# A change to a kernel

A Trainium2 kernel in raw Bass. Each change is traced through the code before it is run; then its result is given, and at the end why.

## The inputs

From the reference program:

~~~python
kernel_name = 'mk_prb_d2_jaxref_r8_552ec3'
~~~

The reference program's inputs, by name, type and shape:

~~~text
L0_attn_x: float32 [2, 1024, 256]
L0_attn_w_qkv: float32 [3072, 256]
L0_attn_w_out: float32 [256, 2048]
L0_attn_q_norm_w: float32 [64]
L0_attn_k_norm_w: float32 [64]
L0_ffn_wq_gate: int32 [704, 256]
L0_ffn_s_gate: float32 [704]
L0_ffn_wq_up: int32 [704, 256]
L0_ffn_s_up: float32 [704]
L0_ffn_wq_down: int32 [256, 704]
L0_ffn_s_down: float32 [256]
L1_attn_ln_w: float32 [256]
L1_attn_ln_b: float32 [256]
L1_attn_W_in: float32 [256, 768]
L1_attn_W_out: float32 [256, 256]
L1_ffn_W_r: float32 [256, 1]
L1_ffn_b_r: float32 [1]
L1_ffn_W1: float32 [256, 1024]
L1_ffn_b1: float32 [1024]
L1_ffn_W2: float32 [1024, 256]
L1_ffn_b2: float32 [256]
L1_ffn_position_ids: int32 [4, 512]
L1_ffn_cache_position: int32 [512]
~~~

## The kernel

This version passes the check below. Parts that the changes do not touch are left out, as marked.

~~~python
from contextlib import ExitStack
import concourse.bass as bass
from concourse import mybir
F32 = mybir.dt.float32
F16 = mybir.dt.float16
BF16 = mybir.dt.bfloat16
I32 = mybir.dt.int32
ALU = mybir.AluOpType
ACT = mybir.ActivationFunctionType
AX = mybir.AxisListType
P = 128
B, S, D = 2, 1024, 256
NT = B * S // P
NI = S // P
KC = D // P
HQ, HKV, HD, WIN = 32, 8, 64, 64
G = HKV
REP = HQ // HKV
# ... lines 19 to 27 left out
H1, D1, ROT1 = 16, 16, 8
W1C = 3 * D // 2
CT = 2 * HD + 2 * ROT1
ITEMS = B * H1
CGR = 32
VW = D1 + 1
HB = 64
KS = 3 * D1
BIG = 32768.0
LAG_X = 4
# ... lines 38 to 45 stand in the diff
FAR = 1000.0
LAG_A = 8
LAG_N = 9
LAG_T = 10
# ... lines 50 to 53 left out
class Tile:
    def __init__(self, m, c):
        self.m, self.c = m, c
        self.par = c % 2
        self.n = c if m is None else m * 2 + c
        self.i = c // 2 if m is None else m + c // 2
        self.ok = m is not None or 0 <= c < NT
    def back(self, k):
        return Tile(self.m, self.c - k)
    def at(self, lag, g):
        s = g - lag
        return self.back(-(s // G)), s % G
def done(t, g, back=0):
    return t.n * G + (g + 1 - back)
def wait(eng, sem, count):
    if isinstance(count, int) and count <= 0:
        return
    eng.wait_ge(sem, count)
# ... lines 72 to 84 left out
def build(nc, x, w_qkv, w_o, q_w, k_w, w_gate, w_up, s_gate, s_up, w_down, s_down, ln_w, ln_b, w_in, w_r,
          pos_table, masks, eye, w_out1, b_r, w1, b1, w2, b2, before, fold, slots, out):
    with ExitStack() as ctx:
        idf = ctx.enter_context(nc.sbuf_tensor("idf", [P, P], F32))
        xn2_all = ctx.enter_context(nc.sbuf_tensor("xn2_all", [P, NT, D + 1], F32))
        qkv1_all = ctx.enter_context(nc.sbuf_tensor("qkv1_all", [P, ITEMS * NI * (2 * D1 + VW)], F32))
# ... lines 91 to 93 left out
def layer0(nc, whole, idf, xn2_all, qkv1_all, x, w_qkv, w_o, q_w, k_w, w_gate, w_up, s_gate, s_up, w_down, s_down,
           ln_w, ln_b, w_in, w_r, pos_table, masks, eye, out):
    with ExitStack() as ctx:
        def sb(name, shape, dt=F32):
            return ctx.enter_context(nc.sbuf_tensor(name, shape, dt))
        def ps(name, shape, dt=F32):
            return ctx.enter_context(nc.psum_tensor(name, shape, dt))
        def sem(name):
            return whole.enter_context(nc.semaphore(name))
# ... lines 103 to 119 left out
        idh = sb("idh", [P, P], F16)
# ... lines 121 to 146 left out
        qt = sb("qt", [P, 2, REP, P], F16)
# ... lines 148 to 174 left out
        sc = ps("sc", [P, 2, REP, WIN])
# ... lines 176 to 182 left out
        ld = [sem(f"ld{j}") for j in range(6)]
# ... lines 184 to 190 left out
        s_ = {n: sem(n) for n in names}
        xa_ld = [sem(f"xa_ld{j}") for j in range(2)]
        xc_ld = [sem(f"xc_ld{j}") for j in range(2)]
        tab_ld = [sem(f"tab_ld{j}") for j in range(2)]
        tabr_ld = [sem(f"tabr_ld{j}") for j in range(2)]
        vca = [sem(f"v_carried{j}") for j in range(G)]
        vnw = [sem(f"v_placed{j}") for j in range(G)]
        x1_st = [sem(f"x1_stored{j}") for j in range(2)]
        xs_st = [sem(f"xs_stored{j}") for j in range(2)]
        qs_st = sem("qk_stored")
# ... lines 201 to 294 left out
        def _(act):
            def ev(dst, src, scale=1.0):
                return act.activation(dst, src, ACT.Copy, scale=scale)
# ... lines 298 to 506 left out
        def _(pool):
# ... lines 508 to 517 left out
            def slot(T, g):
# ... lines 519 to 533 left out
                if t.ok:
# ... lines 535 to 538 left out
                    pool.tensor_tensor(t1[:, b, :, :], t1[:, b, :, :], rm[:, b, :].unsqueeze(2).broadcast_to([P, NH, HD]),
                                       ALU.mult).then_inc(s_["pool_v"], 1)
# ... lines 541 to 543 left out
                if g == 6 and T.ok:
                    pool.wait_ge(tab_ld[T.par], T.i * 16 + 16)
                    wait(pool, s_["dve_A"], done(T.back(2), G - 1))
# ... lines 547 to 558 left out
                if g == 4 and t.ok:
                    pool.wait_ge(s_["dve_xa"], t.n + 1)
                    pool.tensor_tensor(xl1[:, :], xl1[:, :], lnw[:, :], ALU.mult).then_inc(s_["pool_lw"], 1)
                    pool.wait_ge(s_["pool_lw"], t.n + 1)
                    pool.tensor_tensor(xl1[:, :], xl1[:, :], lnb[:, :], ALU.add).then_inc(s_["pool_xa"], 1)
                t = T.back(4)
                if g == 2 and t.ok:
# ... lines 566 to 570 left out
                    pool.tensor_tensor(r1[:, :, :], heads, tabr[:, t.par, 0:ROT1].unsqueeze(1).broadcast_to(
                        [P, 2 * H1, ROT1]), ALU.mult).then_inc(s_["pool_r1"], 1)
                    pool.tensor_tensor(r2[:, :, :].rearrange("p h (c a) -> p h c a", a=2), swapped,
                                       tabr[:, t.par, ROT1:2 * ROT1].rearrange("p (c a) -> p c a", a=2).unsqueeze(1)
                                       .broadcast_to([P, 2 * H1, ROT1 // 2, 2]), ALU.mult).then_inc(s_["pool_r2"], 1)
                    pool.wait_ge(s_["pool_r1"], t.n + 1)
                    pool.wait_ge(s_["pool_r2"], t.n + 1)
                    pool.tensor_tensor(heads, r1[:, :, :], r2[:, :, :], ALU.add).then_inc(s_["pool_rope"], 1)
            steps(pool, slot)
        @block.tensor
        def _(pe):
# ... lines 582 to 585 left out
            def slot(T, g):
                t, k = T.at(LAG_A, g)
                if t.ok:
                    if k == 0:
                        pe.wait_ge(s_["dve_xl"], t.n + 1)
                    back = 1 if k >= 5 else 2
                    if k == 0:
                        back = 1
                    if k == 1:
                        back = 2
                        wait(pe, s_["act_l1"], (t.n - 2) * 2)
                    wait(pe, s_["act_A"], done(t, k, back))
                    wait(pe, s_["dve_A"], done(t, k, back))
# ... lines 599 to 663 left out
                if g == 4 and T.ok:
                    pe.wait_ge(s_["dve_xn"], T.n + 1)
                    t = T.back(1)
                    wait(pe, s_["act_A"], done(t, 3)) if t.ok else None
                    wait(pe, s_["dve_A"], done(t, 3)) if t.ok else None
                    for c in range(KC):
                        ins = pe.transpose(EXTRA[:, c * P:(c + 1) * P], xn[:, c * P:(c + 1) * P], idf[:, :])
                    ins.then_inc(s_["pe_lnt"], 1)
                t = T.back(3)
                if g == 5 and t.ok:
# ... lines 674 to 676 left out
                    elif T.back(1).ok:
                        pe.wait_ge(s_["act_A"], done(T.back(1), 3))
                        pe.wait_ge(s_["dve_A"], done(T.back(1), 3))
                    wait(pe, s_["act_l1"], t.n * 2)
                    for c in range(KC):
                        ins = pe.transpose(EXTRA[:, c * P:(c + 1) * P], xl1[:, c * P:(c + 1) * P], idf[:, :])
                    ins.then_inc(s_["pe_xat"], 1)
                if g in (6, 7) and t.ok:
                    h = g - 6
                    if h == 0:
                        pe.wait_ge(s_["act_xat"], t.n + 1)
                    wait(pe, s_["act_l1"], t.n * 2 + h)
                    for c in range(KC):
                        ins = pe.matmul(EXTRA[:, 0:W1C], xt1[:, c, :], win[:, c, h * W1C:(h + 1) * W1C],
# ... lines 691 to 706 stand in the diff
    for c in range(SLOTS):
# ... lines 708 to 726 stand in the diff
        def ps(name, shape, dt=F32):
            return ctx.enter_context(nc.psum_tensor("l1_" + name, shape, dt))
        def sem(name):
            return ctx.enter_context(nc.semaphore("l1_" + name))
        n_qk = ITEMS * NI * 2 * D1
        qk1 = qkv1_all[:, 0:n_qk].rearrange("p (n i e) -> p n i e", n=ITEMS, i=NI)
        vv1 = qkv1_all[:, n_qk:].rearrange("p (n i e) -> p n i e", n=ITEMS, i=NI)
        idh = sb("idh", [P, P], F16)
        ctxn = sb("ctxn", [P, NI, B * D])
        wt1 = sb("wt1", [P, KC, DFF])
        bt1 = sb("bt1", [P, DFF // P])
        wt2 = sb("wt2", [P, DFF // P, D])
        bt2 = sb("bt2", [P, D])
        wou = sb("wou", [P, KC, D])
        brt = sb("brt", [P, 1])
        bef = sb("bef", [P, P])
        ones = sb("ones", [P, P])
        iot = sb("iot", [P, CAP])
# ... lines 745 to 751 stand in the diff
        sel = sb("sel", [P, B, NI])
# ... lines 753 to 760 stand in the diff
        blk = sb("blk", [P, D])
        spread = sb("spread", [P, NI, P])
        x1s = sb("x1s", [P, NT, D])
        nq = sb("nq", [P, 2, 2, NI, 2, HB], F16)
        qt = sb("qt", [P, 4, S], F16)
        kt = sb("kt", [P, 4, S], F16)
        mxv = sb("mxv", [P, 2, NI])
# ... lines 768 to 812 stand in the diff
                row = HB * (t % 2) + KS
                sp.wait_ge(s_["act_sc"], SC["M", t] + 1)
# ... lines 815 to 823 stand in the diff
        def _(act):
# ... lines 825 to 842 stand in the diff
                    y = c - LAG_E
                    if item(y):
# ... lines 845 to 858 stand in the diff
                        act.wait_ge(s_["pe_sc"], k + 1)
                        for r in range(2):
                            wait(act, mr_st[t % 2][r], t // 2 * 16)
# ... lines 862 to 887 stand in the diff
                if k == 0:
                    dve.wait_ge(row_st, 16 * B)
                else:
                    dve.wait_ge(s_["m_copy"], k)
                dve.max(top[:, k, :], rest).then_inc(s_["m_top"], 1)
                dve.wait_ge(s_["m_top"], k + 1)
                if k < CAP // 8 - 1:
                    dve.match_replace(wrest[:, k % 2, :], top[:, k, :], rest, NEVER).then_inc(s_["m_copy"], 1)
                else:
                    dve.tensor_copy(thr_r[:, :], top[:, k, 7:8].broadcast_to([B, P])).then_inc(s_["mod_dve"], 1)
# ... lines 898 to 917 stand in the diff
                    dve.tensor_tensor(hot_b, iot[:, :].unsqueeze(1).unsqueeze(1).broadcast_to([P, B, NI, CAP]),
                                      pos[:, :, :].unsqueeze(3).broadcast_to([P, B, NI, CAP]),
                                      ALU.is_equal).then_inc(s_["mod_dve"], 1)
                    dve.wait_ge(s_["mod_dve"], MOD["hot"])
# ... lines 922 to 936 stand in the diff
                    if item(x):
                        k = ("X", x, u)
# ... lines 939 to 965 stand in the diff
                        ).then_inc(s_["set_pool1"], 1)
            pool.wait_ge(s_["set_pool1"], 1)
            for a in range(2):
                ins = pool.memset(nq[:, a, 1, :, :, KS:KS + 2].rearrange("p i h e -> p (i h) e"), BIG)
            ins.then_inc(s_["set_pool1"], 1)
            pool.wait_ge(s_["set_pool1"], 2)
            for c in range(SLOTS):
                t = c - LAG_M
                if item(t):
                    b = t % 2
                    pool.wait_ge(s_["dve_mx"], MX["X", t, NI - 1] + 1)
                    if t >= 2:
                        pool.wait_ge(s_["pe_sc"], SC["M", t - 2] + 1)
                    pool.tensor_scalar(mxs[:, b, :], mxv[:, b, :], -1.0 / BIG, None, ALU.mult).then_inc(s_["pool_neg"], 1)
                    pool.wait_ge(s_["pool_neg"], t + 1)
                    pool.tensor_copy(mhl[:, b, 0, :], mxs[:, b, :]).then_inc(s_["pool_mhi"], 1)
                    pool.wait_ge(s_["pool_mhi"], t + 1)
                    pool.tensor_tensor(mhl[:, b, 1, :], mxs[:, b, :], mhl[:, b, 0, :], ALU.subtract
                                       ).then_inc(s_["pool_mh"], 1)
# ... lines 985 to 991 stand in the diff
                    q_lo, k_lo = nq[:, b, 0, :, h, D1:2 * D1], nq[:, b, 1, :, h, 2 * D1:3 * D1]
                    pool.tensor_copy(q_hi, q.unsqueeze(2).broadcast_to([P, NI, 2, D1]))
                    pool.tensor_copy(k_hi, k.unsqueeze(2).broadcast_to([P, NI, 2, D1])).then_inc(s_["pool_hi"], 1)
# ... lines 995 to 1058 stand in the diff
                    for h in range(2):
# ... lines 1060 to 1066 stand in the diff
                        if item(y):
                            r, k = HB * (y % 2), SC["E", y, u, h]
# ... lines 1069 to 1094 stand in the diff
                        k = SC["M", t]
                        pe.wait_ge(s_["pool_mh"], t + 1)
# ... lines 1097 to 1134 stand in the diff
    a = {k: np.asarray(v) for k, v in inputs.items()}
    c = np.ascontiguousarray
    x = a["L0_attn_x"].reshape(B, S // P, P, D).transpose(1, 0, 2, 3).reshape(B * S, D)
    w = a["L0_attn_w_qkv"]
# ... lines 1139 to 1143 left out
    w1 = a["L1_attn_W_in"].reshape(D, 3, H1, D1).transpose(0, 2, 1, 3)
# ... lines 1145 to 1163 left out
def constants():
# ... lines 1165 to 1168 left out
        return np.arange(S, dtype=f)[:, None] * inv[None, :]
# ... lines 1170 to 1178 left out
    before = np.triu(np.ones((P, P), f), 1)
    fold = np.zeros((2, 2, CGR, 2, D1 + 1), f)
    for half in range(2):
# ... lines 1182 to 1199 left out
~~~

## The check

Each version is built for the chip and then run in the instruction-level simulator with its race detector on. The run must end, and the outputs must be finite and agree with the reference within bounds. A version can fail by a data race, a semaphore race, a deadlock, NaN or inf, wrong values, a read of memory that it has not written, or a refusal by the build. The simulator fills memory that was never written with NaN and refuses most reads of bytes that still belong to an earlier tile.

## Change 1, to the kernel above

~~~diff
--- before.py
+++ after.py
@@ -38,8 +38,9 @@
 LAG_M = 5
 LAG_E = 7
 LAG_C = 8
+LAG_F = 9
 SLOTS = ITEMS + LAG_C
-TAIL = ITEMS + LAG_X
+SLOT_O = 26
 DFF = 4 * D
 CAP = S // 16
 NEVER = -3.0e38
@@ -691,16 +692,23 @@
                                         start=(c == 0), stop=(c == KC - 1))
                     ins.then_inc(s_["pe_l1"], 1)
             steps(pe, slot)
+PIECES = {0: ((1, 2, 1),), 1: ((1, 3, 0), (1, 3, 1)), 4: ((0, 0, 0), (0, 0, 1)), 5: ((0, 1, 0),), 6: ((0, 1, 1),),
+          7: ((0, 2, 0),)}
+def fold_at(c, u):
+    t = c - LAG_F if u == 2 else ITEMS - 1
+    return t if 0 <= t < ITEMS - 1 and u == 2 or (c, u) == (SLOTS - 1, 4) else None
 def score_units():
     order = []
     for c in range(SLOTS):
         for u in range(NI):
             if 0 <= c - LAG_E < ITEMS:
                 order += [("E", c - LAG_E, u, h) for h in range(2)]
-            if u == 2 and 0 <= c - 2 < ITEMS:
-                order.append(("T", c - 2))
+            if u in (0, 6) and 0 <= c - 2 < ITEMS:
+                order.append(("T", c - 2, u // 6))
             if u == 4 and 0 <= c - LAG_M < ITEMS:
                 order.append(("M", c - LAG_M))
+            if u == 7 and 0 <= c - SLOT_O < NI:
+                order.append(("C", c - SLOT_O))
     return {unit: k for k, unit in enumerate(order)}
 def max_units():
     order = []
@@ -708,19 +716,15 @@
         for u in range(NI):
             if 0 <= c - LAG_X < ITEMS:
                 order.append(("X", c - LAG_X, u))
-            if u == 5 and 0 <= c - LAG_C < ITEMS:
-                order.append(("F", c - LAG_C))
-    where, before, last = {}, {}, {0: 0, 1: 0}
-    for k, unit in enumerate(order):
-        late = unit[0] == "F" and unit[1] >= TAIL - LAG_C
-        where[unit] = 0 if late else k % 2
-        before[unit] = last[where[unit]]
-        last[where[unit]] = k + 1
-    return {unit: k for k, unit in enumerate(order)}, where, before, last
+            if fold_at(c, u) is not None:
+                order.append(("F", fold_at(c, u)))
+            if u == 3 and 0 <= c - SLOT_O - 1 < NI:
+                order.append(("Y", c - SLOT_O - 1))
+    return {unit: k for k, unit in enumerate(order)}
 def layer1(nc, idf, xn2_all, qkv1_all, w_out1, b_r, w1, b1, w2, b2, before, fold, slots, out):
     SC = score_units()
-    MX, MX_SLOT, MX_FREE, MX_LAST = max_units()
-    NSC = 3
+    MX = max_units()
+    NSC, NPR = 3, 6
     with ExitStack() as ctx:
         def sb(name, shape, dt=F32):
             return ctx.enter_context(nc.sbuf_tensor("l1_" + name, shape, dt))
@@ -745,7 +749,8 @@
         wcol = sb("wcol", [P, B, NI])
         wts = sb("wts", [B * NI, P])
         wrow = sb("wrow", [B, S])
-        wrest = sb("wrest", [B, 2, S])
+        big = sb("big", [P, 2, S])
+        wrest = big[0:B, :, :]
         top = sb("top", [B, CAP // 8, 8])
         thr_r = sb("thr_r", [B, P])
         thr = sb("thr", [P, B])
@@ -753,8 +758,7 @@
         fac = sb("fac", [P, B, NI])
         off = sb("off", [P, B, NI])
         pos = sb("pos", [P, B, NI])
-        hot = sb("hot", [P, NI, B, CAP])
-        hotw = sb("hotw", [P, NI, B, CAP])
+        hot, hotw = (big[:, j, :].rearrange("p (i b c) -> p i b c", i=NI, b=B) for j in range(2))
         xg = sb("xg", [P, D])
         xgt = sb("xgt", [P, KC, P])
         hid = sb("hid", [P, DFF // P, P])
@@ -768,45 +772,46 @@
         mxs = sb("mxs", [P, 2, NI])
         mhl = sb("mhl", [P, 2, 2, NI], F16)
         mrow = sb("mrow", [2 * NI, 2, P], F16)
-        prob = sb("prob", [P, 4, S])
-        acs = sb("acs", [P, S // 2])
+        prob = sb("prob", [P, NPR, S])
+        acs = sb("acs", [P, 2, S // 2])
         fol = sb("fol", [P, 2 * VW])
         rcs = sb("rcs", [P, 4, 2])
         ctt = sb("ctt", [P, 2, KC, P])
         ysb = sb("ysb", [P, 4, D])
+        xf = sb("xf", [P, 2, D])
         mx = ps("mx", [P, 2, S])
         sc = ps("sc1", [P, NSC, S // 2])
         acc = ps("acc", [P, S // 2])
         sch = [sc[:, j, :].bitcast(F16) for j in range(NSC)]
-        mod_a, mod_b = mx[:, 1, 0:512], mx[:, 1, 512:1024]
-        ld_w, ld_x1, ld_br = sem("ld_w"), sem("ld_x1"), sem("ld_br")
-        N_W = 8
-        MOD = {n: k + 1 for order in ("wt thrt pos spr xg xgt hid blk", "xgs xgts hids",
-                                      "w wts thr thrs sel off idx hot hotw sprs blks") for k, n in enumerate(order.split())}
+        ld_s, ld_w, ld_x1, ld_br = sem("ld_s"), sem("ld_w"), sem("ld_x1"), sem("ld_br")
+        MOD = {n: k + 1 for order in ("wt thrt pos spr0 spr1 xg xgt hid0 hid1 blk",
+                                      "spr0s spr1s xgs xgts hid0s hid1s",
+                                      "w wts thr thrs sel off idx hot hotw blks") for k, n in enumerate(order.split())}
         names = ("mod_pe mod_act mod_dve m_copy m_top m_fac set_dve1 set_pool1 "
                  "pool_hi pool_split pool_neg pool_mhi pool_mh "
                  "pe_sc act_sc pe_mx dve_mx pe_pv act_acc dve_or "
-                 "pe_ct act_ct pe_y dve_y dve_base").split()
+                 "pe_ct act_ct pe_y dve_y set_acc pool_xf pool_base").split()
         s_ = {n: sem(n) for n in names}
         row_st = sem("router_rows")
         mr_st = [[sem(f"max_placed{r}_{j}") for r in range(2)] for j in range(2)]
         y_st = [sem(f"y_stored{j}") for j in range(4)]
+        TILES = [i * B + b for b in range(B) for i in range(NI)]
         def item(n):
             return 0 <= n < ITEMS
         block = ctx.enter_context(nc.Block())
         @block.sync
         def _(sp):
             sp.dma_start(brt[:, :], b_r.broadcast_to([P, 1])).then_inc(ld_br, 16)
-            sp.dma_start(fol[:, :], fold).then_inc(ld_w, 16)
+            sp.dma_start(bef[:, :], before).then_inc(ld_s, 16)
+            sp.dma_start(iot[:, :], slots.broadcast_to([P, CAP])).then_inc(ld_s, 16)
+            sp.dma_start(bt1[:, :], b1).then_inc(ld_s, 16)
+            sp.dma_start(bt2[:, :], b2.broadcast_to([P, D])).then_inc(ld_s, 16)
+            sp.dma_start(fol[:, :], fold).then_inc(ld_s, 16)
             sp.wait_ge(s_["mod_dve"], MOD["wts"])
             for b in range(B):
                 sp.dma_start(wrow[b:b + 1, :], wts[b * NI:(b + 1) * NI, :]).then_inc(row_st, 16)
-            sp.dma_start(bef[:, :], before).then_inc(ld_w, 16)
-            sp.dma_start(iot[:, :], slots.broadcast_to([P, CAP])).then_inc(ld_w, 16)
             sp.dma_start(wt1[:, :, :], w1).then_inc(ld_w, 16)
-            sp.dma_start(bt1[:, :], b1).then_inc(ld_w, 16)
             sp.dma_start(wt2[:, :, :], w2).then_inc(ld_w, 16)
-            sp.dma_start(bt2[:, :], b2.broadcast_to([P, D])).then_inc(ld_w, 16)
             sp.dma_start(wou[:, :, :], w_out1).then_inc(ld_w, 16)
             sp.dma_start(x1s[:, :, :], out.rearrange("(n p) d -> p n d", p=P)).then_inc(ld_x1, 16)
             for t in range(ITEMS):
@@ -815,9 +820,13 @@
                 for r in range(2):
                     sp.dma_start(qt[row + r:row + r + 1, t // 2 % 4, :],
                                  mrow[r * NI:(r + 1) * NI, t % 2, :]).then_inc(mr_st[t % 2][r], 16)
-            for n in range(NT):
-                sp.wait_ge(s_["dve_y"], n + 1)
-                sp.dma_start(out[n * P:(n + 1) * P, :], ysb[:, n % 4, :]).then_inc(y_st[n % 4], 16)
+            for r in range(NT):
+                n = TILES[r]
+                if r < NI:
+                    sp.wait_ge(s_["dve_mx"], MX["Y", r] + 1)
+                else:
+                    sp.wait_ge(s_["dve_y"], r - NI + 1)
+                sp.dma_start(out[n * P:(n + 1) * P, :], ysb[:, r % 4, :]).then_inc(y_st[r % 4], 16)
             for j in range(4):
                 sp.wait_ge(y_st[j], 16 * (NT // 4))
         @block.scalar
@@ -825,18 +834,23 @@
             def ev(dst, src):
                 return act.activation(dst, src, ACT.Copy)
             def mod(c, u):
-                if (c, u) == (TAIL + 1, 2):
+                if (c, u) in ((4, 5), (4, 7)):
+                    f = u // 7
+                    act.wait_ge(s_["mod_pe"], MOD[f"spr{f}"])
+                    ev(spread[:, f * 4:f * 4 + 4, :], acc[:, :].rearrange("p (i t) -> p i t", i=4)).then_inc(s_["mod_act"], 1)
+                if (c, u) == (5, 3):
                     act.wait_ge(s_["mod_pe"], MOD["xg"])
-                    ev(xg[:, :], mod_a[:, 0:D]).then_inc(s_["mod_act"], 1)
-                if (c, u) == (TAIL + 1, 4):
+                    ev(xg[:, :], acc[:, 0:D]).then_inc(s_["mod_act"], 1)
+                if (c, u) == (5, 5):
                     act.wait_ge(s_["mod_pe"], MOD["xgt"])
-                    ev(xgt[:, :, :], mod_b[:, 0:D].rearrange("p (k t) -> p k t", k=KC)).then_inc(s_["mod_act"], 1)
-                if (c, u) == (TAIL + 3, 3):
-                    act.wait_ge(ld_w, 16 * N_W)
-                    act.wait_ge(s_["mod_pe"], MOD["hid"])
-                    for f in range(DFF // P):
-                        ins = act.activation(hid[:, f, :], mx[:, 1, f * P:(f + 1) * P], ACT.Gelu_apprx_tanh,
-                                             bias=bt1[:, f:f + 1])
+                    ev(xgt[:, :, :], acc[:, 0:D].rearrange("p (k t) -> p k t", k=KC)).then_inc(s_["mod_act"], 1)
+                if (c, u) in ((6, 0), (6, 2)):
+                    half = u // 2
+                    act.wait_ge(ld_s, 16 * 5)
+                    act.wait_ge(s_["mod_pe"], MOD[f"hid{half}"])
+                    for f in range(4):
+                        ins = act.activation(hid[:, half * 4 + f, :], acc[:, f * P:(f + 1) * P], ACT.Gelu_apprx_tanh,
+                                             bias=bt1[:, half * 4 + f:half * 4 + f + 1])
                     ins.then_inc(s_["mod_act"], 1)
             for c in range(SLOTS):
                 for u in range(NI):
@@ -845,14 +859,17 @@
                         for h in range(2):
                             k = SC["E", y, u, h]
                             act.wait_ge(s_["pe_sc"], k + 1)
-                            wait(act, s_["pe_pv"], y * 4 + u // 2 - 1)
-                            act.activation(prob[:, u % 4, h * 512:(h + 1) * 512], sc[:, k % NSC, :], ACT.Exp,
+                            if y * NI + u >= NPR:
+                                act.wait_ge(s_["pe_pv"], (y * NI + u - NPR) // 2 * 2 + 2)
+                            act.activation(prob[:, (y * NI + u) % NPR, h * 512:(h + 1) * 512], sc[:, k % NSC, :], ACT.Exp,
                                            scale=D1 ** -0.5).then_inc(s_["act_sc"], 1)
                     t = c - 2
-                    if u == 2 and item(t):
-                        k = SC["T", t]
+                    if u in (0, 6) and item(t):
+                        half = u // 6
+                        k = SC["T", t, half]
                         act.wait_ge(s_["pe_sc"], k + 1)
-                        ev((kt if t % 2 else qt)[:, t // 2 % 4, :], sch[k % NSC]).then_inc(s_["act_sc"], 1)
+                        ev((kt if t % 2 else qt)[:, t // 2 % 4, half * 512:(half + 1) * 512], sch[k % NSC][:, 0:512]
+                           ).then_inc(s_["act_sc"], 1)
                     t = c - LAG_M
                     if u == 4 and item(t):
                         k = SC["M", t]
@@ -862,26 +879,33 @@
                         ev(mrow[:, t % 2, :], sch[k % NSC][0:2 * NI, 0:P]).then_inc(s_["act_sc"], 1)
                     t = c - LAG_C
                     if u == 2 and item(t):
-                        act.wait_ge(s_["pe_pv"], t * 4 + 4)
-                        if t > 0:
-                            act.wait_ge(s_["pe_mx"], MX["F", t - 1] + 1)
-                        ev(acs[:, :], acc[:, :]).then_inc(s_["act_acc"], 1)
+                        act.wait_ge(s_["pe_pv"], t * 8 + 8)
+                        if t >= 2:
+                            act.wait_ge(s_["pe_mx"], MX["F", t - 2] + 1)
+                        ev(acs[:, t % 2, :], acc[:, :]).then_inc(s_["act_acc"], 1)
+                    i = c - SLOT_O
+                    if u == 7 and 0 <= i < NI:
+                        k = SC["C", i]
+                        act.wait_ge(s_["pe_sc"], k + 1)
+                        if i >= 2:
+                            act.wait_ge(s_["pe_mx"], MX["Y", i - 2] + 1)
+                        ev(ctt[:, i % 2, :, :], sc[:, k % NSC, 0:D].rearrange("p (k t) -> p k t", k=KC)
+                           ).then_inc(s_["act_sc"], 1)
                     mod(c, u)
-            for n in range(NT):
-                act.wait_ge(s_["pe_ct"], n + 1)
-                wait(act, s_["pe_y"], n - 1)
-                ev(ctt[:, n % 2, :, :], mx[:, 0, n % 2 * 512:n % 2 * 512 + D].rearrange("p (k t) -> p k t", k=KC)
-                   ).then_inc(s_["act_ct"], 1)
+            act.wait_ge(s_["pe_mx"], len(MX))
+            for i in range(NI):
+                act.wait_ge(s_["pe_ct"], i + 1)
+                wait(act, s_["pe_y"], i - 1)
+                ev(ctt[:, i % 2, :, :], mx[:, i % 2, 0:D].rearrange("p (k t) -> p k t", k=KC)).then_inc(s_["act_ct"], 1)
         @block.vector
         def _(dve):
             dve.memset(ones[:, :], 1.0)
-            dve.memset(acc[:, :], 0.0)
             dve.tensor_copy(idh[:, :], idf[:, :]).then_inc(s_["set_dve1"], 1)
             dve.wait_ge(ld_br, 16)
             dve.tensor_tensor(wcol[:, :, :], xn2_all[:, :, D].rearrange("p (i b) -> p b i", b=B),
                               brt[:, :].unsqueeze(2).broadcast_to([P, B, NI]), ALU.add).then_inc(s_["mod_dve"], 1)
             dve.wait_ge(s_["mod_pe"], MOD["wt"])
-            dve.tensor_copy(wts[:, :], mod_a[0:B * NI, 0:P]).then_inc(s_["mod_dve"], 1)
+            dve.tensor_copy(wts[:, :], acc[0:B * NI, 0:P]).then_inc(s_["mod_dve"], 1)
             def pick(k):
                 rest = wrow if k == 0 else wrest[:, (k - 1) % 2, :]
                 rest = rest[:, :] if k == 0 else rest
@@ -898,20 +922,20 @@
             def mod(c, u):
                 if c < 4 and u in (3, 7):
                     pick(c * 2 + u // 4)
-                if (c, u) == (TAIL, 1):
-                    dve.wait_ge(ld_w, 16 * N_W)
+                if (c, u) == (4, 1):
+                    dve.wait_ge(ld_s, 16 * 5)
                     dve.wait_ge(s_["mod_pe"], MOD["thrt"])
-                    dve.tensor_copy(thr[:, :], mod_a[:, 0:B]).then_inc(s_["mod_dve"], 1)
+                    dve.tensor_copy(thr[:, :], acc[:, 0:B]).then_inc(s_["mod_dve"], 1)
                     dve.wait_ge(s_["mod_dve"], MOD["thrs"])
                     dve.tensor_tensor(sel[:, :, :], wcol[:, :, :], thr[:, :].unsqueeze(2).broadcast_to([P, B, NI]),
                                       ALU.is_gt).then_inc(s_["mod_dve"], 1)
                     dve.wait_ge(s_["mod_dve"], MOD["sel"])
                     dve.tensor_scalar(fac[:, :, :], sel[:, :, :], -1.0, 2.0, ALU.mult, ALU.add).then_inc(s_["m_fac"], 1)
                     dve.tensor_scalar(off[:, :, :], sel[:, :, :], -FAR, FAR, ALU.mult, ALU.add).then_inc(s_["mod_dve"], 1)
-                if (c, u) == (TAIL, 3):
+                if (c, u) == (4, 3):
                     dve.wait_ge(s_["mod_dve"], MOD["off"])
                     dve.wait_ge(s_["mod_pe"], MOD["pos"])
-                    dve.tensor_tensor(pos[:, :, :], mod_b[:, 0:B * NI].rearrange("p (b i) -> p b i", b=B), off[:, :, :],
+                    dve.tensor_tensor(pos[:, :, :], acc[:, 0:B * NI].rearrange("p (b i) -> p b i", b=B), off[:, :, :],
                                       ALU.add).then_inc(s_["mod_dve"], 1)
                     dve.wait_ge(s_["mod_dve"], MOD["idx"])
                     hot_b = hot[:, :, :, :].rearrange("p i b c -> p b i c")
@@ -922,15 +946,11 @@
                     dve.tensor_tensor(hotw[:, :, :, :].rearrange("p i b c -> p b i c"), hot_b,
                                       wcol[:, :, :].unsqueeze(3).broadcast_to([P, B, NI, CAP]),
                                       ALU.mult).then_inc(s_["mod_dve"], 1)
-                if (c, u) == (TAIL, 6):
-                    dve.wait_ge(s_["mod_pe"], MOD["spr"])
-                    dve.tensor_copy(spread[:, :, :].rearrange("p i t -> p (i t)"), mx[:, 1, :]).then_inc(s_["mod_dve"], 1)
-                if c == TAIL + 1 and u < 4:
-                    dve.wait_ge(s_["m_fac"], 1)
-                    dve.wait_ge(ld_x1, 16)
-                    for n in range(u * 4, u * 4 + 4):
-                        dve.scalar_tensor_tensor(x1s[:, n, :], xn2_all[:, n, 0:D], fac[:, n % B, n // B:n // B + 1],
-                                                 x1s[:, n, :], ALU.mult, ALU.add).then_inc(s_["dve_base"], 1)
+                if (c, u) == (7, 0):
+                    dve.wait_ge(s_["mod_pe"], MOD["blk"])
+                    dve.tensor_tensor(blk[:, :], acc[:, 0:D], bt2[:, :], ALU.add).then_inc(s_["mod_dve"], 1)
+                    dve.wait_ge(s_["mod_dve"], MOD["blks"])
+                    dve.memset(acc[:, :], 0.0).then_inc(s_["set_acc"], 1)
             for c in range(SLOTS):
                 for u in range(NI):
                     x = c - LAG_X
@@ -939,27 +959,35 @@
                         if u == 0:
                             wait(dve, s_["pool_mh"], x - 1)
                         dve.wait_ge(s_["pe_mx"], MX[k] + 1)
-                        dve.tensor_reduce(mxv[:, x % 2, u:u + 1], mx[:, MX_SLOT[k], :], AX.X, ALU.max
+                        dve.tensor_reduce(mxv[:, x % 2, u:u + 1], mx[:, MX[k] % 2, :], AX.X, ALU.max
                                           ).then_inc(s_["dve_mx"], 1)
-                    t = c - LAG_C
-                    if u == 5 and item(t):
+                    t = fold_at(c, u)
+                    if t is not None:
                         k = ("F", t)
                         dve.wait_ge(s_["pe_mx"], MX[k] + 1)
-                        o = mx[:, MX_SLOT[k], 0:4 * 2 * VW].rearrange("p (t h e) -> p t h e", t=4, h=2)
+                        o = mx[:, MX[k] % 2, 0:4 * 2 * VW].rearrange("p (t h e) -> p t h e", t=4, h=2)
                         dve.reciprocal(rcs[:, :, :], o[:, :, :, D1]).then_inc(s_["dve_or"], 1)
                         dve.wait_ge(s_["dve_or"], t + 1)
                         dve.tensor_tensor(ctxn[:, :, t * D1:(t + 1) * D1].rearrange("p (h t) e -> p t h e", h=2),
                                           o[:, :, :, 0:D1], rcs[:, :, :].unsqueeze(3).broadcast_to([P, 4, 2, D1]),
                                           ALU.mult).then_inc(s_["dve_mx"], 1)
+                    i = c - SLOT_O - 1
+                    if u == 3 and 0 <= i < NI:
+                        k = ("Y", i)
+                        dve.wait_ge(s_["pe_mx"], MX[k] + 1)
+                        dve.wait_ge(s_["pool_base"], i + 1)
+                        if i >= 4:
+                            dve.wait_ge(y_st[i % 4], 16 * (i // 4))
+                        dve.tensor_tensor(ysb[:, i % 4, :], mx[:, MX[k] % 2, 0:D], x1s[:, TILES[i], :], ALU.add
+                                          ).then_inc(s_["dve_mx"], 1)
                     mod(c, u)
-            dve.wait_ge(s_["mod_pe"], MOD["blk"])
-            dve.tensor_tensor(blk[:, :], mod_a[:, 0:D], bt2[:, :], ALU.add).then_inc(s_["mod_dve"], 1)
-            dve.wait_ge(s_["dve_base"], NT)
-            for n in range(NT):
-                dve.wait_ge(s_["pe_y"], n + 1)
-                if n >= 4:
-                    dve.wait_ge(y_st[n % 4], 16 * (n // 4))
-                dve.tensor_tensor(ysb[:, n % 4, :], sc[:, n % NSC, 0:D], x1s[:, n, :], ALU.add).then_inc(s_["dve_y"], 1)
+            for i in range(NI):
+                r = NI + i
+                dve.wait_ge(s_["pe_y"], i + 1)
+                dve.wait_ge(s_["pool_base"], r + 1)
+                dve.wait_ge(y_st[r % 4], 16 * (r // 4))
+                dve.tensor_tensor(ysb[:, r % 4, :], sc[:, i % NSC, 0:D], x1s[:, TILES[r], :], ALU.add
+                                  ).then_inc(s_["dve_y"], 1)
         @block.gpsimd
         def _(pool):
             pool.memset(nq[:, :, :, :, :, :].rearrange("p a j i h e -> p (a j i h e)"), 0.0
@@ -985,7 +1013,7 @@
                 if item(c):
                     b, h = c // 2 % 2, c % 2
                     if c >= 4:
-                        pool.wait_ge(s_["pe_sc"], SC["T", (c // 2 - 2) * 2 + 1] + 1)
+                        pool.wait_ge(s_["pe_sc"], SC["T", (c // 2 - 2) * 2 + 1, 1] + 1)
                     q, k = qk1[:, c, :, 0:D1], qk1[:, c, :, D1:2 * D1]
                     q_hi = nq[:, b, 0, :, h, 0:4 * D1].rearrange("p i (j s d) -> p i j s d", j=2, s=2)[:, :, :, 0, :]
                     k_hi = nq[:, b, 1, :, h, 0:2 * D1].rearrange("p i (j d) -> p i j d", j=2)
@@ -995,64 +1023,97 @@
                     pool.wait_ge(s_["pool_hi"], c + 1)
                     pool.tensor_tensor(q_lo, q, q_hi[:, :, 0, :], ALU.subtract)
                     pool.tensor_tensor(k_lo, k, k_hi[:, :, 0, :], ALU.subtract).then_inc(s_["pool_split"], 1)
+                r = c - LAG_C
+                if 0 <= r < NT:
+                    n = TILES[r]
+                    if r == 0:
+                        pool.wait_ge(s_["m_fac"], 1)
+                        pool.wait_ge(ld_x1, 16)
+                    wait(pool, s_["pool_base"], r - 1)
+                    pool.tensor_scalar(xf[:, r % 2, :], xn2_all[:, n, 0:D], fac[:, n % B, n // B:n // B + 1], None, ALU.mult
+                                       ).then_inc(s_["pool_xf"], 1)
+                    pool.wait_ge(s_["pool_xf"], r + 1)
+                    pool.tensor_tensor(x1s[:, n, :], xf[:, r % 2, :], x1s[:, n, :], ALU.add).then_inc(s_["pool_base"], 1)
         @block.tensor
         def _(pe):
             pe.wait_ge(s_["set_dve1"], 1)
             pe.wait_ge(s_["mod_dve"], MOD["w"])
-            pe.transpose(mod_a[0:B * NI, 0:P], wcol[:, :, :].rearrange("p b i -> p (b i)"), idf[:, :]
+            pe.transpose(acc[0:B * NI, 0:P], wcol[:, :, :].rearrange("p b i -> p (b i)"), idf[:, :]
                          ).then_inc(s_["mod_pe"], 1)
             def mod(c, u):
-                if (c, u) == (LAG_X, 0):
-                    pe.wait_ge(s_["mod_dve"], MOD["wts"])
-                    pe.wait_ge(ld_w, 16 * N_W)
-                if (c, u) == (TAIL, 0):
+                if (c, u) == (4, 0):
                     pe.wait_ge(s_["mod_dve"], MOD["thr"])
-                    pe.wait_ge(s_["dve_mx"], MX_LAST[1])
-                    pe.transpose(mod_a[:, 0:B], thr_r[:, :], idf[0:B, 0:B]).then_inc(s_["mod_pe"], 1)
-                if (c, u) == (TAIL, 2):
+                    pe.transpose(acc[:, 0:B], thr_r[:, :], idf[0:B, 0:B]).then_inc(s_["mod_pe"], 1)
+                if (c, u) == (4, 2):
+                    pe.wait_ge(ld_s, 16 * 5)
                     pe.wait_ge(s_["mod_dve"], MOD["sel"])
-                    pe.matmul(mod_b[:, 0:B * NI], bef[:, :], sel[:, :, :].rearrange("p b i -> p (b i)"), start=True,
+                    pe.matmul(acc[:, 0:B * NI], bef[:, :], sel[:, :, :].rearrange("p b i -> p (b i)"), start=True,
                               stop=False)
                     for b in range(B):
                         for i in range(NI - 1):
-                            ins = pe.matmul(mod_b[:, b * NI + i + 1:(b + 1) * NI], ones[:, :],
+                            ins = pe.matmul(acc[:, b * NI + i + 1:(b + 1) * NI], ones[:, :],
                                             sel[:, b, i:i + 1].broadcast_to([P, NI - 1 - i]), start=False,
                                             stop=(b == B - 1 and i == NI - 2))
                     ins.then_inc(s_["mod_pe"], 1)
-                if (c, u) == (TAIL, 5):
-                    pe.wait_ge(s_["mod_dve"], MOD["hotw"])
-                    for i in range(NI):
-                        ins = pe.transpose(mx[:, 1, i * P:(i + 1) * P], hotw[:, i, :, :].rearrange("p b c -> p (b c)"),
+                if (c, u) in ((4, 5), (4, 7)):
+                    f = u // 7
+                    if f == 0:
+                        pe.wait_ge(s_["mod_dve"], MOD["hotw"])
+                    else:
+                        pe.wait_ge(s_["mod_act"], MOD["spr0s"])
+                    for i in range(4):
+                        ins = pe.transpose(acc[:, i * P:(i + 1) * P], hotw[:, f * 4 + i, :, :].rearrange("p b c -> p (b c)"),
                                            idf[:, :])
                     ins.then_inc(s_["mod_pe"], 1)
-                if (c, u) == (TAIL + 1, 0):
-                    pe.wait_ge(s_["mod_dve"], MOD["sprs"])
-                    for i in range(NI):
+                if c == 5 and u in (1, 2):
+                    pe.wait_ge(s_["mod_act"], MOD["spr1s"])
+                    for i in range((u - 1) * 4, u * 4):
                         for b in range(B):
-                            ins = pe.matmul(mod_a[b * CAP:(b + 1) * CAP, 0:D], hot[:, i, b, :], xn2_all[:, B * i + b, 0:D],
+                            ins = pe.matmul(acc[b * CAP:(b + 1) * CAP, 0:D], hot[:, i, b, :], xn2_all[:, B * i + b, 0:D],
                                             start=(i == 0), stop=(i == NI - 1))
-                    ins.then_inc(s_["mod_pe"], 1)
-                if (c, u) == (TAIL + 1, 3):
+                    if u == 2:
+                        ins.then_inc(s_["mod_pe"], 1)
+                if (c, u) == (5, 4):
                     pe.wait_ge(s_["mod_act"], MOD["xgs"])
                     for k in range(KC):
-                        ins = pe.transpose(mod_b[:, k * P:(k + 1) * P], xg[:, k * P:(k + 1) * P], idf[:, :])
+                        ins = pe.transpose(acc[:, k * P:(k + 1) * P], xg[:, k * P:(k + 1) * P], idf[:, :])
                     ins.then_inc(s_["mod_pe"], 1)
-                if (c, u) == (TAIL + 1, 6):
-                    pe.wait_ge(s_["mod_act"], MOD["xgts"])
-                    for f in range(DFF // P):
+                if (c, u) in ((5, 6), (6, 1)):
+                    half = c - 5
+                    pe.wait_ge(ld_w, 16 * 3)
+                    pe.wait_ge(s_["mod_act"], MOD["hid0s" if half else "xgts"])
+                    for f in range(4):
                         for k in range(KC):
-                            ins = pe.matmul(mx[:, 1, f * P:(f + 1) * P], wt1[:, k, f * P:(f + 1) * P],
+                            ins = pe.matmul(acc[:, f * P:(f + 1) * P], wt1[:, k, (half * 4 + f) * P:(half * 4 + f + 1) * P],
                                             xgt[:, k, :], start=(k == 0), stop=(k == KC - 1))
                     ins.then_inc(s_["mod_pe"], 1)
+                if c == 6 and u in (4, 6):
+                    pe.wait_ge(s_["mod_act"], MOD["hid1s"])
+                    for f in range((u - 4) * 2, (u - 4) * 2 + 4):
+                        ins = pe.matmul(acc[:, 0:D], hid[:, f, :], wt2[:, f, :], start=(f == 0), stop=(f == DFF // P - 1))
+                    if u == 6:
+                        ins.then_inc(s_["mod_pe"], 1)
+            def piece(v, p, a):
+                if (p, a) == (0, 0):
+                    if v == 0:
+                        pe.wait_ge(s_["set_acc"], 1)
+                    wait(pe, s_["act_acc"], v)
+                pe.wait_ge(s_["act_sc"], SC["E", v, 2 * p + 1, 1] + 1)
+                for k in (2 * p, 2 * p + 1):
+                    for h in range(2):
+                        g, q = CGR * (2 * h + k % 2), h * 512 + a * 256
+                        ins = pe.matmul(acc[g:g + VW, a * 256:(a + 1) * 256], vv1[:, v, k, :],
+                                        prob[:, (v * NI + k) % NPR, q:q + 256],
+                                        start=(p == 0 and a == 0), stop=(p == 3 and a == 1))
+                ins.then_inc(s_["pe_pv"], 1)
             for c in range(SLOTS):
                 for u in range(NI):
-                    mod(c, u)
                     x, y = c - LAG_X, c - LAG_E
                     if item(x):
                         kx = ("X", x, u)
                         if u == 0:
-                            pe.wait_ge(s_["act_sc"], SC["T", x // 2 * 2 + 1] + 1)
-                        wait(pe, s_["dve_mx"], MX_FREE[kx])
+                            pe.wait_ge(s_["act_sc"], SC["T", x // 2 * 2 + 1, 1] + 1)
+                        wait(pe, s_["dve_mx"], MX[kx] - 1)
                     if item(y) and u == 0:
                         for r in range(2):
                             pe.wait_ge(mr_st[y % 2][r], 16 * (y // 2 + 1))
@@ -1060,7 +1121,7 @@
                         keys = slice(h * 512, (h + 1) * 512)
                         if item(x):
                             r = HB * (x % 2)
-                            ins = pe.matmul(mx[:, MX_SLOT[kx], keys], qt[r:r + KS, x // 2 % 4, u * P:(u + 1) * P],
+                            ins = pe.matmul(mx[:, MX[kx] % 2, keys], qt[r:r + KS, x // 2 % 4, u * P:(u + 1) * P],
                                             kt[r:r + KS, x // 2 % 4, keys], start=True, stop=True)
                             if h == 1:
                                 ins.then_inc(s_["pe_mx"], 1)
@@ -1069,26 +1130,20 @@
                             wait(pe, s_["act_sc"], k + 1 - NSC)
                             pe.matmul(sc[:, k % NSC, :], kt[r:r + KS + 2, y // 2 % 4, u * P:(u + 1) * P],
                                       qt[r:r + KS + 2, y // 2 % 4, keys], start=True, stop=True).then_inc(s_["pe_sc"], 1)
-                    v = y if u > 1 else y - 1
-                    if u % 2 == 1 and item(v):
-                        p = u // 2 - 1 if u > 1 else 3
-                        if p == 0:
-                            wait(pe, s_["act_acc"], v)
-                        pe.wait_ge(s_["act_sc"], SC["E", v, 2 * p + 1, 1] + 1)
-                        for k in (2 * p, 2 * p + 1):
-                            for h in range(2):
-                                g = CGR * (2 * h + k % 2)
-                                ins = pe.matmul(acc[g:g + VW, :], vv1[:, v, k, :], prob[:, k % 4, h * 512:(h + 1) * 512],
-                                                start=(p == 0), stop=(p == 3))
-                        ins.then_inc(s_["pe_pv"], 1)
+                        if u in PIECES and h < len(PIECES[u]):
+                            back, p, a = PIECES[u][h]
+                            if item(y - back):
+                                piece(y - back, p, a)
                     t = c - 2
-                    if u == 2 and item(t):
-                        k = SC["T", t]
+                    if u in (0, 6) and item(t):
+                        half = u // 6
+                        k = SC["T", t, half]
                         pe.wait_ge(s_["pool_split"], t // 2 * 2 + 2)
                         wait(pe, s_["act_sc"], k + 1 - NSC)
-                        for i in range(NI):
+                        for i in range(4):
                             ins = pe.transpose(sch[k % NSC][:, i * P:(i + 1) * P],
-                                               nq[:, t // 2 % 2, t % 2, i, :, :].rearrange("p h e -> p (h e)"), idh[:, :])
+                                               nq[:, t // 2 % 2, t % 2, half * 4 + i, :, :].rearrange("p h e -> p (h e)"),
+                                               idh[:, :])
                         ins.then_inc(s_["pe_sc"], 1)
                     t = c - LAG_M
                     if u == 4 and item(t):
@@ -1097,38 +1152,51 @@
                         wait(pe, s_["act_sc"], k + 1 - NSC)
                         pe.transpose(sch[k % NSC][0:2 * NI, 0:P], mhl[:, t % 2, :, :].rearrange("p r i -> p (r i)"),
                                      idh[:, :]).then_inc(s_["pe_sc"], 1)
-                    t = c - LAG_C
-                    if u == 5 and item(t):
+                    t = fold_at(c, u)
+                    if t is not None:
                         k = ("F", t)
+                        if t == 0:
+                            pe.wait_ge(ld_s, 16 * 5)
                         pe.wait_ge(s_["act_acc"], t + 1)
-                        wait(pe, s_["dve_mx"], MX_FREE[k])
+                        wait(pe, s_["dve_mx"], MX[k] - 1)
                         for i in range(4):
-                            ins = pe.matmul(mx[:, MX_SLOT[k], i * 2 * VW:(i + 1) * 2 * VW], acs[:, i * P:(i + 1) * P],
+                            ins = pe.matmul(mx[:, MX[k] % 2, i * 2 * VW:(i + 1) * 2 * VW], acs[:, t % 2, i * P:(i + 1) * P],
                                             fol[:, :], start=True, stop=True)
                         ins.then_inc(s_["pe_mx"], 1)
-            pe.wait_ge(s_["mod_act"], MOD["hids"])
-            for f in range(DFF // P):
-                ins = pe.matmul(mod_a[:, 0:D], hid[:, f, :], wt2[:, f, :], start=(f == 0), stop=(f == DFF // P - 1))
-            ins.then_inc(s_["mod_pe"], 1)
+                    i = c - SLOT_O
+                    if u == 7 and 0 <= i < NI:
+                        k = SC["C", i]
+                        pe.wait_ge(s_["dve_mx"], MX["F", H1 - 1] + 1)
+                        wait(pe, s_["act_sc"], k + 1 - NSC)
+                        for j in range(KC):
+                            ins = pe.transpose(sc[:, k % NSC, j * P:(j + 1) * P], ctxn[:, i, j * P:(j + 1) * P], idf[:, :])
+                        ins.then_inc(s_["pe_sc"], 1)
+                    i = c - SLOT_O - 1
+                    if u == 3 and 0 <= i < NI:
+                        k = ("Y", i)
+                        if i == 0:
+                            pe.wait_ge(s_["mod_dve"], MOD["blks"])
+                        pe.wait_ge(s_["act_sc"], SC["C", i] + 1)
+                        wait(pe, s_["dve_mx"], MX[k] - 1)
+                        for j in range(KC):
+                            pe.matmul(mx[:, MX[k] % 2, 0:D], ctt[:, i % 2, j, :], wou[:, j, :], start=(j == 0), stop=False)
+                        pe.matmul(mx[:, MX[k] % 2, 0:D], spread[0:CAP, i, :], blk[0:CAP, :], start=False, stop=True
+                                  ).then_inc(s_["pe_mx"], 1)
+                    mod(c, u)
             pe.wait_ge(s_["dve_mx"], len(MX))
-            for n in range(NT + 1):
-                if n < NT:
-                    i, b = n // B, n % B
-                    wait(pe, s_["act_ct"], n - 1)
-                    for c in range(KC):
-                        ins = pe.transpose(mx[:, 0, n % 2 * 512 + c * P:n % 2 * 512 + (c + 1) * P],
-                                           ctxn[:, i, b * D + c * P:b * D + (c + 1) * P], idf[:, :])
+            for i in range(NI + 1):
+                if i < NI:
+                    wait(pe, s_["act_ct"], i - 1)
+                    for j in range(KC):
+                        ins = pe.transpose(mx[:, i % 2, j * P:(j + 1) * P], ctxn[:, i, D + j * P:D + (j + 1) * P], idf[:, :])
                     ins.then_inc(s_["pe_ct"], 1)
-                if n > 0:
-                    k = n - 1
-                    i, b = k // B, k % B
+                if i > 0:
+                    k = i - 1
                     pe.wait_ge(s_["act_ct"], k + 1)
                     wait(pe, s_["dve_y"], k - NSC + 1)
-                    for c in range(KC):
-                        pe.matmul(sc[:, k % NSC, 0:D], ctt[:, k % 2, c, :], wou[:, c, :], start=(c == 0), stop=False)
-                    if k == 0:
-                        pe.wait_ge(s_["mod_dve"], MOD["blks"])
-                    pe.matmul(sc[:, k % NSC, 0:D], spread[b * CAP:(b + 1) * CAP, i, :], blk[b * CAP:(b + 1) * CAP, :],
+                    for j in range(KC):
+                        pe.matmul(sc[:, k % NSC, 0:D], ctt[:, k % 2, j, :], wou[:, j, :], start=(j == 0), stop=False)
+                    pe.matmul(sc[:, k % NSC, 0:D], spread[CAP:2 * CAP, k, :], blk[CAP:2 * CAP, :],
                               start=False, stop=True).then_inc(s_["pe_y"], 1)
 def layouts(inputs):
     import numpy as np
~~~

### Trace

1. Hunks in order.
   - Constants: LAG_F=9, SLOT_O=26; TAIL removed.
   - `score_units`: T split into halves; C units added.
   - `max_units`: F moved, Y added, slot now `MX[k] % 2`.
   - Buffers: `big` holds `wrest`/`hot`/`hotw`; `prob` has 6 slots, `acs` 2, `xf` is new.
   - The router/MLP chain moves from `mx` to bank `acc`, at slots 4 to 7.
   - SP: load order changes; output stores follow `TILES`.
   - ACT: T halves, C evacuation, new prob wait.
   - DVE: chain at 4 to 7, Y adds into `ysb`, short tail.
   - Pool: base sum through `xf` into `x1s`.
   - PE: pieces, T halves, C, Y, and a tail for batch 1.

2. Constants: ITEMS=32, NI=8, SLOTS=40. `fold_at(c, 2)` gives t=c-9, so t=0 at slot 9 and t=30 at slot 39; t=31 comes at (39,4). Every item folds once. PE, DVE and `max_units` all visit X, F, Y in that order inside a (c,u), so `pe_mx` and `dve_mx` count alike. `wait(pe, s_["dve_mx"], MX[k] - 1)` frees unit k-2, the one with the same parity. The two-slot ring is sound.

3. Does the score ring hold? The order is E, T, M, C in `score_units`, on PE and on ACT. `k + 1 - NSC` frees unit k-3. T halves use columns 0:512 of the fp16 view and land in `half * 512`. X for x=0 waits for T(1,1), issued at (3,6), before (4,0). Pool at c=4 waits for that same T(1,1). The ring holds.

4. Do the pieces accumulate correctly? For item v: (0,0),(0,1) at u=4, (1,0) at 5, (1,1) at 6, (2,0) at 7, then (2,1) at u=0 and (3,0),(3,1) at u=1 of the next slot. That makes eight increments, matching `t * 8 + 8`. The start flag is set only at p=0, a=0, once per quadrant (g = 0, 64, 32, 96). The Trainium skill's PSUM page says first_mm clears the bits of the whole bank in that quadrant, so a=1 of p=0 overwrites and later pieces add. Rows 17 to 31 of each quadrant hold the zeros from the memset at (7,0), ordered by `set_acc`.

5. Prob ring: for n=y*8+u the wait is `(n - 6) // 2 * 2 + 2`. For n=6 it is 2, so both pieces of pair 0 are done; for n=8 it is 4. PE issues pair 0 at u=4 and of the E units it needs only those up to u=1. The wait can be met and slot n%6 is free.

6. The chain in `acc`: wt is read by wts; thrt waits for thr; pos waits for sel, which follows thrs; spr0 waits for hotw, after idx; spr1 waits for spr0s; xg for spr1s; xgt for xgs; hid0 for xgts; hid1 for hid0s; blk for hid1s. Each new writer of the bank follows the last reader. The `MOD` counts match the increments (DVE 10, ACT 6, PE 10). `hot` over `wrest`: the picks end at (3,7) and hot is written at (4,3) on the same DVE after `mod_dve` waits; the last read of wrest is covered by `m_top`.

7. Loads: five DMAs use `ld_s`, three use `ld_w`; the waits ask for 80 and 48, the full sums. `wou` is among the three waited for at (5,6).

8. Pool base: r=c-8. `xf[r % 2]` is guarded by `pool_base` ≥ r-1, and the add by `pool_xf` ≥ r+1. Operands are in SBUF. `fac` comes through `m_fac`. DVE waits `pool_base` ≥ i+1 before Y. The orders agree with `TILES`.

9. C and Y: C i at (26+i, 7), after F 15 at slot 24. ctxn columns 0:256 belong to items 0 to 15, complete by then. `ctt[i % 2]` is guarded by Y i-2. Y i at (27+i, 3).

10. Output buffers: DVE for Y has `if i >= 4: dve.wait_ge(y_st[i % 4], 16 * (i // 4))`. For i=0..3, at slots 27 to 30, no wait. For i=4, at (31,3), it waits for `y_st[0]` ≥ 16. Who raises it? Only SP, in `for r in range(NT)`: `sp.dma_start(out[...], ysb[:, r % 4, :]).then_inc(y_st[r % 4], 16)`.

11. Where does SP stand then? That loop is at the indentation of `for t in range(ITEMS):` and after it. The item loop waits `sp.wait_ge(s_["act_sc"], SC["M", t] + 1)` for every t to 31. M t is at slot t+5, so M 31 is at (36,4). SP cannot reach the store of r=0 before slot 36 has run on PE and ACT.

12. Can PE and ACT reach slot 36 with DVE held at (31,3)? Y 4 never increments `dve_mx`, whose value stays at MX["Y",4]. PE may issue X(27,4), whose index is one higher and whose wait equals MX["Y",4]. X(27,5) at (31,5) needs `dve_mx` ≥ MX["Y",4]+1, which is not met. PE stops in slot 31, so M 27 at slot 32 is never produced. SP can serve at most M 26 (slot 31) and then waits at t=27. The cycle is DVE → y_st[0] → SP → act_sc M 27 → PE → dve_mx → DVE. No other increment of `y_st` is printed.

13. Was this cycle present in the old form? There the adds into `ysb` came after all slots, when every M had been done, so SP was free. Moving Y into the slots made it. It does not depend on timing: the counts are fixed.

14. Remaining: tail r=8..15 waits `y_st[r % 4]` ≥ 16*(r//4), satisfiable had SP been free. SBUF: prob +8 KiB, acs +2, xf +2, big -8, about +4 KiB net; the total cannot be formed because allocations are left out. PSUM is 4+3+1=8 banks. The ACT tail wait on `len(MX)` protects `ctt`.

15. Weighing: no earlier race, stale read or illegal operand was found up to slot 31. The cycle through SP is certain on every schedule. Forecast: the run stops with DVE waiting for `y_st[0]`, SP for `act_sc` and PE for `dve_mx`, a deadlock.

Verdict before the run: it deadlocks (chance of passing: 3 in 100).

### Result

The version deadlocked.

~~~text
DeadlockException: Deadlock detected!
simulate(): machine quiescent with 45 timeline(s) still parked — deadlock:
  core 0 I-10765: parked on SemWait { wait: SyncWait { sync_type: semaphore, id: 216, ant_name: Some("l1_pe_sc"), wait_mode: sem_ge_imm, wait_value: Some(486), wait_reg: None }, receive_overhead_ns: 4 }
  core 0 I-11836: parked on SemWait { wait: SyncWait { sync_type: semaphore, id: 235, ant_name: Some("l1_y_stored0"), wait_mode: sem_ge_imm, wait_value: Some(16), wait_reg: None }, receive_overhead_ns: 7 }
  core 0 I-12440: parked on SemWait { wait: SyncWait { sync_type: semaphore, id: 219, ant_name: Some("l1_dve_mx"), wait_mode: sem_ge_imm, wait_value: Some(252), wait_reg: None }, receive_overhead_ns: 8 }
  core 0 I-15699: parked on SemWait { wait: SyncWait { sync_type: semaphore, id: 219, ant_name: Some("l1_dve_mx"), wait_mode: sem_ge_imm, wait_value: Some(248), wait_reg: None }, receive_overhead_ns: 29 }
[cut]
~~~

## Trying a fix

Steps 10 to 12 found this fault. DVE waits for l1_y_stored0 at 16, PE for l1_dve_mx at 248 (X(27,5)), Pool for 252 (t=27), ACT for l1_pe_sc at 486 (E(24,5,0)); no SP wait appears before the cut. SP must issue batch 0's stores between its items.

~~~diff
--- before.py
+++ after.py
@@ -821,10 +821,12 @@
                     sp.dma_start(qt[row + r:row + r + 1, t // 2 % 4, :],
                                  mrow[r * NI:(r + 1) * NI, t % 2, :]).then_inc(mr_st[t % 2][r], 16)
-            for r in range(NT):
+                r = t + LAG_M - SLOT_O - 1
+                if 0 <= r < NI:
+                    n = TILES[r]
+                    sp.wait_ge(s_["dve_mx"], MX["Y", r] + 1)
+                    sp.dma_start(out[n * P:(n + 1) * P, :], ysb[:, r % 4, :]).then_inc(y_st[r % 4], 16)
+            for r in range(NI, NT):
                 n = TILES[r]
-                if r < NI:
-                    sp.wait_ge(s_["dve_mx"], MX["Y", r] + 1)
-                else:
-                    sp.wait_ge(s_["dve_y"], r - NI + 1)
+                sp.wait_ge(s_["dve_y"], r - NI + 1)
                 sp.dma_start(out[n * P:(n + 1) * P, :], ysb[:, r % 4, :]).then_inc(y_st[r % 4], 16)
             for j in range(4):
~~~

Store r now follows item t=22+r. M t and Y r both fall in slot 27+r, so SP waits only for work of that slot, and store 0 is issued before Y 4 in slot 31. Each store still waits for its own Y, and each `y_st` still totals 64. No buffer grows. The risk is a fault in slots 31 to 39, in the tail or in the values, which the deadlock hid; the counts there agree. Chance of passing: 86 in 100.

The patched version failed with a data race.

~~~text
RaceCondition: Single-core race (core 0)
WRITE(l1_rcs) without proper synchronization with prior op READ(l1_rcs) which is DVE instruction #2082, but this WRITE is only synchronized with DVE instructions through #2081.
Prior Instruction I-11944 : DVE TensorTensor wait:S[l1_dve_or]>=28 out=[dt.float32@l1_ctxn_set+432:[[4096, 128], [512, 4], [2048, 2], [1, 16]]] in=[dt.float32@l1_mx_set+1024:[[2048, 128], [17, 8], [1, 16]], dt.float32@l1_rcs_set:[[8, 128], [1, 8], [0, 16]]] op=AluOpType.mult  update:S[l1_dve_mx]++1
Current Instruction I-11946 : DVE Reciprocal wait:S[l1_pe_mx]>=293 out=[dt.float32@l1_rcs_set:[[8, 128], [1, 8]]] in=[dt.float32@l1_mx_set+16:[[2048, 128], [17, 8]]]  update:S[l1_dve_or]++1
~~~

### A second try, on top of the first

The run shows that the first fault is gone: DVE has passed slot 31, and a race which the deadlock hid now shows. The prior op waits for `dve_or` 28, so it is F 27's multiply, reading `rcs`. The current one waits for `pe_mx` 293, so it is F 28's reciprocal, writing `rcs`: 256 X, 8 Y and 28 F units give index 292. PE issues F 28 after `dve_mx` reaches `MX[k] - 1`, 291, while F 27 ends at 292. Earlier folds had X units between them; the X units end in slot 35, so F 27 at (36,2) and F 28 at (37,2) are neighbours, as are F 29 to F 31. The change's `LAG_F` and `max_units` order set this off. The repair must make the reciprocal wait for the preceding unit; one printed line covers all folds.

~~~diff
--- before.py
+++ after.py
@@ -969,4 +969,5 @@
                         dve.wait_ge(s_["pe_mx"], MX[k] + 1)
                         o = mx[:, MX[k] % 2, 0:4 * 2 * VW].rearrange("p (t h e) -> p t h e", t=4, h=2)
+                        dve.wait_ge(s_["dve_mx"], MX[k])
                         dve.reciprocal(rcs[:, :, :], o[:, :, :, D1]).then_inc(s_["dve_or"], 1)
                         dve.wait_ge(s_["dve_or"], t + 1)
~~~

`MX[k]` completed units include every earlier fold, so each reciprocal is ordered after the previous multiply's read of `rcs`; for F 28 the count is 292. All counted increments come from earlier DVE instructions, so the wait can always be met, and later increments follow it. No space is added. The tail's `sc`, `ctt` and `ysb` reuse carries its own waits; what remains is a fault or wrong values after slot 37. Chance of passing: 88 in 100.

The patched version passed the check.

The passing run confirms both patches together, deadlock and race; the patched version was not run on a chip. The new wait cures the `rcs` fault. After an X unit it orders more than needed, because there PE's wait for `MX[k] - 1` already covers the fold before. By the counts, a wait for `MX["F", t - 1] + 1` from t = 1 on, or two `rcs` slots, would do.

"`LAG_F` and `max_units` order set this off" is right for F 28, but for F 29 to F 31 it misses the removed `late` rule. "The counts there agree" left out whether the waits order neighbouring folds on `rcs`; they did not.

## Why change 1 failed

The deciding rule comes from the code: a queue that waits in program order cannot reach the increment behind that wait until the wait is met. The old kernel added into `ysb` after all slots, when SP could finish its item loop. A chip would hang too (not run), since the same semaphore waits are unsatisfiable.

The second run gives another rule: the checker wants an engine instruction's read and the next overwrite ordered by waits or an explicit drain, on one engine too, and the order may pass through another engine. No run shows that the missing wait gives wrong values. Before the change, X(31,6) and X(31,7) stood between F 27 and F 28, so PE's `MX_FREE` wait for 283 covered F 27. For F 29 to F 31, `late` kept the folds in slot 0 of `mx`, so that wait held each until the fold before it was done.

The trace in hindsight. Steps 10 to 12 decided the first result, and they hold: the `y_st` wait, the store loop behind SP's item loop, and PE's stop at X(27,5).

The trace did not examine `rcs`. Step 2 found the two-slot `mx` ring sound, which holds for `mx`, but its wait on unit k-2 leaves the neighbouring unit uncovered. Once X units no longer stood between folds, the checker objected to the one-slot `rcs`.

To carry over. When a step that refills a buffer is moved earlier into a pipelined loop and waits for the buffer's store to finish, check where the storing queue stands in its own program, and whether the waits before that store need progress beyond the moved step. When a ring's slots or the order of its units change, check also the side buffers that its old waits protected.
